# A change to a kernel

A Trainium2 kernel in raw Bass. Each change is traced through the code before it is run; then its result is given, and at the end why.

## The inputs

The reference program's inputs, by name, type and shape:

~~~text
L0_attn_x: float32 [2, 1024, 128]
L0_attn_Wq: float32 [128, 128]
L0_attn_Wk: float32 [128, 128]
L0_attn_Wv: float32 [128, 128]
L0_attn_Wo: float32 [128, 128]
L0_attn_W_down_kv: float32 [128, 32]
L0_attn_W_up_k: float32 [32, 128]
L0_attn_W_up_v: float32 [32, 128]
L0_ffn_router_w: float32 [128, 8]
L0_ffn_w1: float32 [8, 128, 512]
L0_ffn_w2: float32 [8, 512, 128]
L1_attn_attn_norm_w: float32 [128]
L1_attn_Wq: float32 [128, 1024]
L1_attn_Wk: float32 [128, 1024]
L1_attn_Wv: float32 [128, 1024]
L1_attn_Wo: float32 [1024, 128]
L1_attn_attn_out_norm_w: float32 [128]
L1_attn_mlp_norm_w: float32 [128]
L1_attn_Wgate: float32 [128, 512]
L1_attn_Wup: float32 [128, 512]
L1_attn_Wdown: float32 [512, 128]
L1_ffn_router_w: float32 [8, 128]
L1_ffn_wg: float32 [8, 128, 512]
L1_ffn_wu: float32 [8, 128, 512]
L1_ffn_wd: float32 [8, 512, 128]
~~~

## The kernel

This version passes the check below. Parts that the changes do not touch are left out, as marked.

~~~python
from contextlib import ExitStack
import numpy as np
import concourse.bass as bass
from concourse import mybir
ALU = mybir.AluOpType
ACT = mybir.ActivationFunctionType
AX = mybir.AxisListType.X
F32 = mybir.dt.float32
BF16 = mybir.dt.bfloat16
I32 = mybir.dt.int32
P = 128
B, S, D = 2, 1024, 128
T = B * S
NT = T // P
SB = S // P
EPS = 1e-5
H0, HD = 16, 8
GH = 4
# ... lines 19 to 21 left out
CLAMP = 10000.0
# ... lines 23 to 27 left out
def load_stack(sp, dram, stack, group, half, loaded):
    for a in range(NPART):
        sp.dma_start(stack[a * NPART * HD:(a + 1) * NPART * HD, half, 0, :, :],
                     dram["parts"][0, half, group, a, :, :, :].unsqueeze(0).to_broadcast([NPART, HD, GH, S])
                     ).then_inc(loaded, 16)
    keys = dram["parts"][1, half, group, :, :, :, :].rearrange("k r h t -> (k r) h t")
    sp.dma_start(stack[0:KR, half, 1, :, :], keys.unsqueeze(0).to_broadcast([NPART, NPART * HD, GH, S])).then_inc(loaded, 16)
def host_constants():
    i = np.arange(S, dtype=np.float32)
    p = np.arange(P)
    c = np.float32(-DECAY)
    ramp = np.stack([np.exp(c * i), np.exp(-c * i)]).astype(np.float32)
    u = np.arange(2 * S - P)[None, :] - (S - P) - p[:, None]
    bound = (np.float32(CLAMP) * np.exp(-c * u.astype(np.float32))).astype(np.float32)
    rest = np.where(u > 0, np.exp(2 * c * u.astype(np.float32)), 1.0).astype(np.float32)
    ident = np.eye(P, dtype=np.float32)
    before = (p[:, None] < p[None, :]).astype(np.float32)
    return {
        "c_ramp": np.ascontiguousarray(np.broadcast_to(ramp[None], (P, 2, S))),
        "c_bound": bound, "c_rest": rest, "c_ident": ident, "c_before": before,
# ... lines 48 to 54 stand in the diff
        sb, ps, sem = tools(nc, ctx)
        wq, wk, wv = (sb(n, [P, D]) for n in ("wq", "wk", "wv"))
        wd, wu = sb("wd", [P, LAT]), sb("wu", [LAT, 2, D])
        wkv, wkv_t, l_t = sb("wkv", [P, D]), sb("wkv_t", [P, D]), sb("l_t", [LAT, P])
        w_qk, w_val = sb("w_qk", [P, 2, D]), sb("w_val", [P, D])
        ramp = sb("ramp", [P, 2, S])
        raw = sb("raw", [P, 2, T])
        full = sb("full", [P, 2, T])
        left = sb("left", [P, 2, T])
        parts = sb("parts", [P, 4, NPART, T], BF16)
        ones, extent, limits = sb("ones", [P, 1]), sb("extent", [P, 4]), sb("limits", [1, 8])
        bank = [ps(f"setup{i}", [P, 512]) for i in range(8)]
# ... lines 67 to 75 left out
        x_tok, x_t, ident, v_src = mem["x_tok"], mem["x_t"], mem["ident"], mem["v_src"]
        block = ctx.enter_context(nc.Block())
# ... lines 78 to 81 left out
        def _(sp):
            sp.dma_start(ident[:, :], io["c_ident"]).then_inc(x_in[0], 16)
# ... lines 84 to 180 left out
        def _(pool):
            pool.memset(stack0[64:96, :, 1, :, :].bitcast(F32), TWO_ONES).then_inc(rows_set, 1)
# ... lines 183 to 233 left out
def tools(nc, ctx, last=False):
# ... lines 235 to 241 left out
    def sb(name, shape, dt=F32):
        return ctx.enter_context(nc.sbuf_tensor(f"{name}_{stage}", shape, dt))
    def ps(name, shape, dt=F32):
        return ctx.enter_context(nc.psum_tensor(f"{name}_{stage}", shape, dt))
    def sem(name):
        taken.append(ctx.enter_context(nc.semaphore(f"{name}_{stage}")))
        return taken[-1]
# ... lines 249 to 260 left out
def attention_scores(nc, mem, dram):
    with ExitStack() as ctx:
        sb, ps, sem = tools(nc, ctx)
        NU = SB * GH + SB // 2
        HALF = S // 2
        NA = SB * GH * 2
# ... lines 267 to 271 left out
        top = sb("top", [P, 2, GH, SB, 2])
# ... lines 273 to 282 left out
        rest, ident, v_src, o_src = mem["rest"], mem["ident"], mem["v_src"], mem["o_src"]
# ... lines 284 to 291 left out
        scored, exped, masked, mask_late = sem("scored"), sem("exped"), sem("masked"), sem("mask_late")
        weighted, o_copied, o_turned, o_inv, o_done = sem("weighted"), sem("o_copied"), sem("o_turned"), sem("o_inv"), sem("o_done")
        block = ctx.enter_context(nc.Block())
# ... lines 295 to 609 left out
def attention_general(nc, mem, dram, io):
    with ExitStack() as ctx:
        sb, ps, sem = tools(nc, ctx)
        queries, keys = sb("queries", [P, S], BF16), sb("keys", [P, S], BF16)
        bound, low, rest = sb("bound", [P, 2 * S - P]), sb("low", [P, 2 * S - P]), mem["rest"]
        raw, clean, number = sb("raw", [P, S]), sb("clean", [P, S]), sb("number", [P, S], I32)
        prob, prob_t = sb("prob", [P, S]), sb("prob_t", [P, S])
        top, neg, denom, inv = (sb(n, [P, 1]) for n in ("top", "neg", "denom", "inv"))
        score, turned_ps, out_ps = ps("score", [P, S]), ps("turned", [P, S]), ps("out", [P, HD])
        loaded, tables, set_up, scored, steps, maxed, exped, turned, t_copied, weighted, done = (
            sem(n) for n in ("loaded", "tables", "set_up", "scored", "steps", "maxed", "exped", "turned", "t_copied",
                             "weighted", "done"))
        ident, v_src, o_src = mem["ident"], mem["v_src"], mem["o_src"]
        passed = sem("passed")
        block = ctx.enter_context(nc.Block())
# ... lines 625 to 639 left out
        def _(sp):
            with general(sp):
                sp.dma_start(bound[:, :], io["c_bound"]).then_inc(tables, 16)
                sp.wait_ge(tables, 16)
                with sp.Fori(0, NG) as g:
                  with sp.Fori(0, GH) as h:
                    hold(sp, done, g * (GH * SB) + h * SB + 1)
                    for a in range(NPART):
                        sp.dma_start(queries[a * NPART * HD:(a + 1) * NPART * HD, :],
                                     parts[0, 0, g, a, :, h, :].unsqueeze(0).to_broadcast([NPART, HD, S])).then_inc(loaded, 16)
                    sp.dma_start(keys[0:KR, :], parts[1, 0, g, :, :, h, :].rearrange("k r t -> (k r) t")
                                 .unsqueeze(0).to_broadcast([NPART, NPART * HD, S])).then_inc(loaded, 16)
# ... lines 652 to 674 left out
        def _(act):
            def body(g, h, shift, n):
                hold(act, maxed, n + 1)
                act.activation(prob[:, :], clean[:, :], ACT.Exp, bias=neg[:, 0:1], accum_out=denom[:, 0:1]).then_inc(exped, 1)
            with general(act):
                head_tiles(act, body)
        @block.vector
        def _(dve):
            def body(g, h, shift, n):
                base = n * STEPS
                def step(k, ins):
                    ins.then_inc(steps, 1)
                    hold(dve, steps, base + k)
                hold(dve, scored, n + 1)
                dve.tensor_copy(raw[:, :], score[:, :]).then_inc(steps, 1)
                def at(table):
# ... lines 691 to 699 left out
                dve.tensor_scalar(neg[:, :], top[:, :], -1.0, None, ALU.mult).then_inc(maxed, 1)
# ... lines 701 to 705 left out
                dve.tensor_scalar(o_heads[:, g, h, (SB - 1) - shift, :], out_ps[:, :], inv[:, 0:1], None, ALU.mult).then_inc(done, 1)
            with general(dve):
                dve.wait_ge(tables, 16)
                dve.tensor_scalar(low[:, :], bound[:, :], -1.0, None, ALU.mult).then_inc(set_up, 1)
                dve.wait_ge(set_up, 1)
                dve.sem_inc(done, 1)
                head_tiles(dve, body)
class Steps:
    def __init__(self, eng, semaphore):
        self.eng, self.semaphore, self.done = eng, semaphore, 0
    def __call__(self, *instructions):
# ... lines 717 to 719 left out
        self.eng.wait_ge(self.semaphore, self.done)
def statistics(dve, mem, step, tiles):
    step(*[dve.bn_stats(mem["stats"][:, t, :], mem["y"][:, t, :]) for t in tiles])
    step(*[dve.bn_aggr(mem["mv"][:, t, :], mem["stats"][:, t, :]) for t in tiles])
def attention_output(nc, mem, io):
    with ExitStack() as ctx:
        sb, ps, sem = tools(nc, ctx)
        wo, a_t = sb("wo", [P, D]), sb("a_t", [P, 2, 512])
        o_tok, ordered = sb("o_tok", [P, NT, D]), sem("ordered")
        turned_ps = [ps(f"turned_ps{i}", [P, 512]) for i in range(2)]
        out_ps = [ps(f"attn_ps{i}", [P, 512]) for i in range(2)]
        loaded, turned, copied, projected, added = (sem(n) for n in ("wo_in", "turned", "copied", "projected", "added"))
        stat_steps = sem("stat_steps")
        ident, o_src, x, y = mem["ident"], mem["o_src"], mem["x_tok"], mem["y"]
        block = ctx.enter_context(nc.Block())
# ... lines 735 to 742 stand in the diff
            for c in range(NT // 4 + 1):
                if c < NT // 4:
                    pe.wait_ge(ordered, c + 1)
                    if c >= 2:
                        pe.wait_ge(copied, c - 1)
                    for k in range(4):
                        last = pe.transpose(turned_ps[c % 2][:, k * P:(k + 1) * P], o_tok[:, 4 * c + k, :], ident[:, :])
                    last.then_inc(turned, 1)
                if c:
                    n = c - 1
                    pe.wait_ge(copied, n + 1)
                    if n >= 2:
                        pe.wait_ge(added, n - 1)
# ... lines 756 to 760 left out
        def _(act):
            for c in range(NT // 4):
                act.wait_ge(turned, c + 1)
                if c >= 2:
                    act.wait_ge(projected, c - 1)
                act.copy(a_t[:, c % 2, :], turned_ps[c % 2][:, :]).then_inc(copied, 1)
        @block.vector
        def _(dve):
# ... lines 769 to 773 left out
            for c in range(NT // 4):
                dve.wait_ge(projected, c + 1)
                dve.tensor_tensor(y[:, 4 * c:4 * c + 4, :], x[:, 4 * c:4 * c + 4, :],
                                  out_ps[c % 2][:, :].rearrange("p (t d) -> p t d", d=D), ALU.add).then_inc(added, 1)
                dve.wait_ge(added, c + 1)
                statistics(dve, mem, step, range(4 * c, 4 * c + 4))
def layer_norm(nc, mem, out=None, io=None, weight=None):
    with ExitStack() as ctx:
        sb, ps, sem = tools(nc, ctx)
        mv = mem["mv"]
        var, std, inv = sb("var", [P, NT]), sb("std", [P, NT]), sb("inv", [P, NT])
        bank = [ps(f"norm_ps{i}", [P, 512]) for i in range(4)]
        steps, var_in, std_in, normed = sem("ln_steps"), sem("var_in"), sem("std_in"), sem("normed")
        turned, copied, stored, w_in = sem("ln_turned"), sem("ln_copied"), sem("ln_stored"), sem("ln_w_in")
        x, y, ident = mem["x_tok"], mem["y"], mem["ident"]
# ... lines 789 to 794 left out
        block = ctx.enter_context(nc.Block())
        @block.vector
        def _(dve):
# ... lines 798 to 805 left out
            for t in range(NT):
                dve.tensor_scalar(x[:, t, :], y[:, t, :], mv[:, t, 0:1], inv[:, t:t + 1],
                                  ALU.subtract, ALU.mult).then_inc(normed, 1)
# ... lines 809 to 817 left out
        def _(act):
            act.wait_ge(var_in, 1)
            act.activation(std[:, :], var[:, :], ACT.Sqrt).then_inc(std_in, 1)
            if weight is not None:
                act.wait_ge(var_in, 2)
                act.activation(std2[:, :], mean[:, :], ACT.Sqrt).then_inc(std_in, 1)
            if out is None:
                for c in range(NT // 4):
                    act.wait_ge(turned, c + 1)
                    act.copy(target[:, c * 512:(c + 1) * 512], bank[c][:, :]).then_inc(copied, 1)
        if out is None:
            @block.tensor
            def _(pe):
                for t in range(NT):
                    pe.wait_ge(ready, t + 1)
                    last = pe.transpose(bank[t // 4][:, t % 4 * P:t % 4 * P + P], to_turn[:, t, :], ident[:, :])
                    if t % 4 == 3:
                        last.then_inc(turned, 1)
        if out is not None or weight is not None:
            @block.sync
            def _(sp):
                if weight is not None:
                    sp.dma_start(w_row[:, :], io[weight].rearrange("(a d) -> a d", a=1).to_broadcast([P, D])).then_inc(w_in, 16)
                    sp.wait_ge(w_in, 16)
                    return
                for c in range(4):
                    sp.wait_ge(normed, NT // 4 * (c + 1))
                    sp.dma_start(out.rearrange("b (t p) d -> p (b t) d", p=P)[:, 4 * c:4 * c + 4, :],
                                 x[:, 4 * c:4 * c + 4, :]).then_inc(stored, 16)
                sp.wait_ge(stored, 64)
E = 8
C0 = T // E
# ... lines 850 to 855 stand in the diff
    rows = E * cap
    table, far = mem[f"slots{layer}"], float(4 * T)
    with ExitStack() as ctx:
# ... lines 859 to 938 stand in the diff
                act.copy(rows_x[k][:, :, 0:D], x[:, :, :]).then_inc(numbered, 1)
        def wide(a):
            return a.unsqueeze(2).to_broadcast([P, NT, E])
        def tiles(a):
            return a.unsqueeze(1).to_broadcast([P, NT, E])
# ... lines 944 to 1049 stand in the diff
                for t in range(NT):
                    pool.indirect_dma_start(table[:, :], bass.IndirectOffsetOnAxis(out_index[k][:, t:t + 1], 0),
                                            rows_x[k][:, t, :], None, bounds_check=rows - 1, oob_is_err=False).then_inc(sent, 16)
            pool.wait_ge(sent, 16 * NT * K)
BITS = 30
def expert_names(layer):
    return (("w1", "w2"), ("wg", "wu", "wd"))[layer]
def load_expert_weights(sp, mem, io, layer):
    names = expert_names(layer)
    up, down, loaded = mem["up_w"], mem["down_w"], mem[f"weights_in{layer}"]
    for j, name in enumerate(names[:-1]):
        sp.dma_start(up[:, j, :, :], io[f"L{layer}_ffn_{name}"].rearrange("e d f -> d e f")).then_inc(loaded, 16)
    sp.dma_start(down[:, :, :], io[f"L{layer}_ffn_{names[-1]}"].rearrange("e (c p) d -> p (e c) d", p=P)).then_inc(loaded, 16)
def experts(nc, mem, io, layer):
    cap = (C0, C1)[layer]
    F, FC = F0, F0 // P
    ups = len(expert_names(layer)) - 1
    tiles = E * cap // P
    chunks = tiles // 4
    K = 1 + layer
    def pieces(e):
        at = e * cap
        while at < (e + 1) * cap:
            end = min((at // P + 1) * P, (e + 1) * cap)
            yield at // P, at % P, at % P + end - at
            at = end
    with ExitStack() as ctx:
        sb, ps, sem = tools(nc, ctx)
# ... lines 1078 to 1081 left out
        turn_ps = [ps(f"xturn_ps{i}", [P, 512]) for i in range(2)]
# ... lines 1083 to 1085 left out
        turned, t_copied, upped, h_in, downed, out_in = (sem(n) for n in ("xturned", "t_copied", "upped", "h_in", "downed", "out_in"))
        acted_in = sem("acted_in")
        ident = mem["ident"]
        w_up, w_down = mem["up_w"], mem["down_w"]
        table, results = mem[f"slots{layer}"], mem[f"results{layer}"]
        block = ctx.enter_context(nc.Block())
        @block.sync
        def _(sp):
            for c in range(chunks):
                sp.dma_start(rows_in[:, 4 * c:4 * c + 4, :],
                             table[4 * c * P:(4 * c + 4) * P, :].rearrange("(k p) d -> p k d", p=P)).then_inc(r_in[c], 16)
            if layer == 0:
                load_linear_weights(sp, mem, io)
            for c in range(chunks):
                sp.wait_ge(r_in[c], 16)
        @block.gpsimd
        def _(pool):
            for t in range(tiles):
                pool.wait_ge(out_in, ((t + 1) * P - 1) // cap + 1)
                pool.wait_ge(r_in[t // 4], 16)
                pool.indirect_dma_start(results[:, :], bass.IndirectOffsetOnAxis(rows_in[:, t, D:RW].bitcast(I32), 0),
                                        rows_out[:, t, :], None, bounds_check=K * T - 1, oob_is_err=False
                                        ).then_inc(mem[f"returned{layer}"], 16)
            pool.wait_ge(mem[f"returned{layer}"], 16 * tiles)
        @block.tensor
        def _(pe):
# ... lines 1112 to 1118 left out
            def up(e, c):
# ... lines 1120 to 1128 left out
            def down(e, k):
                found = list(pieces(e))
                if k < len(found):
                    tile, a, b = found[k]
                    at = tile * P + a - e * cap
# ... lines 1134 to 1168 left out
        def _(dve):
            def rows(c):
# ... lines 1171 to 1194 left out
def combine(nc, mem, io, layer):
    K = 1 + layer
    with ExitStack() as ctx:
        sb, ps, sem = tools(nc, ctx)
        got = [sb(f"got{k}", [P, NT, D]) for k in range(K)]
        loaded = [sem(f"got_in{c}") for c in range(NT // 4)]
        summed, stat_steps = sem("summed"), sem("stat_steps")
        x, y, gate = mem["x_tok"], mem["y"], mem["gate"]
        folding = weight_folding(mem, sb, ps, sem) if layer == 0 else None
        block = ctx.enter_context(nc.Block())
        @block.sync
        def _(sp):
            for c in range(NT // 4):
                for k in range(K):
                    rows = mem[f"results{layer}"][k * T + 4 * c * P:k * T + (4 * c + 4) * P, :]
                    sp.dma_start(got[k][:, 4 * c:4 * c + 4, :], rows.rearrange("(t p) d -> p t d", p=P)).then_inc(loaded[c], 16)
# ... lines 1211 to 1226 left out
            def _(pe):
                fold_weights_products(pe, mem, folding)
            @block.scalar
            def _(act):
                fold_weights_copies(act, mem, folding)
H1 = 8
NC1 = S // P
def rms_norm(nc, mem, io, weight):
    with ExitStack() as ctx:
        sb, ps, sem = tools(nc, ctx)
        w_row = sb("w_row", [P, D])
        square, mean, std, inv = (sb(n, [P, NT]) for n in ("square", "mean", "std", "inv"))
        bank = [ps(f"rms_ps{i}", [P, 512]) for i in range(4)]
        loaded, steps, var_in, std_in, normed, turned, copied = (
            sem(n) for n in ("rms_loaded", "rms_steps", "rms_var", "rms_std", "rms_normed", "rms_turned", "rms_copied"))
        y, h_tok, h_t, ident, mv = mem["y"], mem["h_tok"], mem["h_t"], mem["ident"], mem["mv"]
        block = ctx.enter_context(nc.Block())
        @block.sync
        def _(sp):
            sp.dma_start(w_row[:, :], io[weight].rearrange("(a d) -> a d", a=1).to_broadcast([P, D])).then_inc(loaded, 16)
            sp.wait_ge(loaded, 16)
        @block.vector
        def _(dve):
            step = Steps(dve, steps)
            step(dve.tensor_tensor(square[:, :], mv[:, :, 0], mv[:, :, 0], ALU.mult))
            step(dve.tensor_scalar(square[:, :], square[:, :], EPS, None, ALU.add))
            dve.tensor_tensor(mean[:, :], square[:, :], mv[:, :, 1], ALU.add).then_inc(var_in, 1)
            dve.wait_ge(std_in, 1)
            step(dve.reciprocal(inv[:, :], std[:, :]))
            dve.wait_ge(loaded, 16)
            for t in range(NT):
                dve.scalar_tensor_tensor(h_tok[:, t, :], y[:, t, :], inv[:, t:t + 1], w_row[:, :],
                                         ALU.mult, ALU.mult).then_inc(normed, 1)
        @block.scalar
        def _(act):
            act.wait_ge(var_in, 1)
            act.activation(std[:, :], mean[:, :], ACT.Sqrt).then_inc(std_in, 1)
            for c in range(NT // 4):
                act.wait_ge(turned, c + 1)
                act.copy(h_t[:, c * 512:(c + 1) * 512], bank[c][:, :]).then_inc(copied, 1)
        @block.tensor
        def _(pe):
            for t in range(NT):
                pe.wait_ge(normed, t + 1)
                last = pe.transpose(bank[t // 4][:, t % 4 * P:t % 4 * P + P], h_tok[:, t, :], ident[:, :])
                if t % 4 == 3:
                    last.then_inc(turned, 1)
def load_linear_weights(sp, mem, io):
    loaded = mem["linear_in"]
# ... lines 1276 to 1282 left out
    fold["turn_ps"] = [ps(f"wturn_ps{i}", [P, 3, P]) for i in range(2)]
# ... lines 1284 to 1289 left out
def fold_weights_products(pe, mem, fold):
    turn_ps, fold_ps, turned_w = fold["turn_ps"], fold["fold_ps"], fold["turned_w"]
# ... lines 1292 to 1308 left out
def fold_weights_copies(act, mem, fold):
    a_w, vm_w = mem["a_w"], mem["vm_w"]
    for h in range(H1 + 1):
        if h < H1:
            act.wait_ge(fold["turned"], h + 1)
            if h >= 2:
                act.wait_ge(fold["folded"], h - 1)
            act.copy(fold["turned_w"][:, h % 2, :, :], fold["turn_ps"][h % 2][:, :, :]).then_inc(fold["t_copied"], 1)
        if h:
# ... lines 1318 to 1321 left out
            act.copy(vm_w[:, g, D:2 * D], fold["fold_ps"][g % 2][:, 1, :]).then_inc(fold["f_copied"], 1)
def linear_attention(nc, mem, io):
    with ExitStack() as ctx:
        sb, ps, sem = tools(nc, ctx)
# ... lines 1326 to 1333 left out
        mean, std, inv = sb("o_mean", [P, 2, H1]), sb("o_std", [P, 2, H1]), sb("o_inv", [P, 2, H1])
        heads = sb("heads", [P, H1, D])
        total = sb("heads_sum", [P, D])
        work = [ps(f"work{i}", [P, 4, P]) for i in range(4)]
        outs = [ps(f"outs{i}", [P, 2, 2 * D]) for i in range(4)]
        loaded, set_up, staged = sem("la_loaded"), sem("la_set"), sem("staged")
        q_done, q_copied, s_done, s_copied = sem("q_done"), sem("q_copied"), sem("s_done"), sem("s_copied")
        m_done, m_copied, g_done, g_copied = sem("m_done"), sem("m_copied"), sem("g_done"), sem("g_copied")
        o_done, squared, steps, root_in, root_out, scaled, y_in = (
            sem(n) for n in ("la_o", "squared", "la_steps", "root_in", "root_out", "la_scaled", "y_in"))
        x, y, h_t, h_tok, a_w, vm_w = (mem[n] for n in ("x_tok", "y", "h_t", "h_tok", "a_w", "vm_w"))
        block = ctx.enter_context(nc.Block())
        HH = H1 // 2
        STEPS = 6
        def summed_at(n):
            return n * STEPS + 1
        @block.sync
        def _(sp):
            sp.dma_start(causal[:, :], io["c_causal"]).then_inc(loaded, 16)
            sp.dma_start(mem["w_gate"][:, :], io["L1_attn_Wgate"]).then_inc(mem["mlp_in"], 16)
# ... lines 1354 to 1359 stand in the diff
            for n in range(NT):
                c = n % 2
                if n >= 2:
                    pool.wait_ge(o_done, n - 1)
                pool.tensor_copy(chunk_t[c][:, :], h_t[:, n * P:(n + 1) * P]).then_inc(staged, 1)
                pool.tensor_copy(chunk_k[c][:, :], h_tok[:, n, :]).then_inc(staged, 1)
# ... lines 1366 to 1490 left out
def gated_mlp(nc, mem, io):
    FC = F0 // P
    with ExitStack() as ctx:
        sb, ps, sem = tools(nc, ctx)
# ... lines 1495 to 1498 left out
        upped, acted_in, h_in, downed, added = (sem(n) for n in ("m_upped", "m_acted", "m_h", "m_downed", "m_added"))
# ... lines 1500 to 1502 left out
        block = ctx.enter_context(nc.Block())
# ... lines 1504 to 1529 left out
        def _(act):
            for n in range(NB * FC):
                act.wait_ge(upped, n + 1)
                if n >= 2:
                    act.wait_ge(h_in, n - 1)
                act.activation(acted[:, n % 2, :], up_ps[n % 2][0][:, :], ACT.Silu).then_inc(acted_in, 1)
        @block.vector
        def _(dve):
            step = Steps(dve, stat_steps)
            dve.tensor_tensor(y[:, :, :], y[:, :, :], x[:, :, :], ALU.add).then_inc(around, 1)
            dve.wait_ge(around, 1)
            for b in range(NB + 1):
# ... lines 1542 to 1547 left out
                        dve.tensor_tensor(hidden[:, b % 2, c, :], acted[:, n % 2, :], up_ps[n % 2][1][:, :], ALU.mult).then_inc(h_in, 1)
                if b:
                    dve.wait_ge(downed, b)
                    dve.tensor_tensor(y[:, 4 * b - 4:4 * b, :], y[:, 4 * b - 4:4 * b, :], down_ps[(b - 1) % 2][:, :, :], ALU.add).then_inc(added, 1)
                    dve.wait_ge(added, b)
# ... lines 1553 to 1559 stand in the diff
            "clamps": sb("clamps", [1, 1], I32),
            "slots0": nc.dram_tensor("slots0", (E * C0, RW), F32, kind="Internal").ap(),
            "slots1": nc.dram_tensor("slots1", (E * C1, RW), F32, kind="Internal").ap(),
            "results0": nc.dram_tensor("results0", (T, D), F32, kind="Internal").ap(),
            "results1": nc.dram_tensor("results1", (2 * T, D), F32, kind="Internal").ap(),
# ... lines 1565 to 1572 left out
        mem.update(stats=sb("stats", [P, NT, 6]), mv=sb("mv", [P, NT, 2]))
        with ExitStack() as layer:
            sb, ps, sem = tools(nc, layer)
            mem.update(v_src=sb("v_src", [P, NG, SB, 32]), o_src=sb("o_src", [P, NG, SB, 32]), rest=sb("rest", [P, 2 * S - P]))
            with ExitStack() as scores:
                sb0, _, _ = tools(nc, scores)
                mem["stack0"] = sb0("stack0", [P, 2, 2, GH, S], BF16)
                attention_setup(nc, mem, dram, io)
                attention_scores(nc, mem, dram)
# ... lines 1582 to 1587 stand in the diff
            experts(nc, mem, io, 0)
            mem.update(a_w=sb("a_w", [P, H1, D]), vm_w=sb("vm_w", [P, H1, 2 * D]))
            combine(nc, mem, io, 0)
            mem.update(h_tok=sb("h_tok", [P, NT, D]), h_t=sb("h_t", [P, T]))
            layer_norm(nc, mem, io=io, weight="L1_attn_attn_norm_w")
            with ExitStack() as linear:
                sb, ps, sem = tools(nc, linear)
                mem.update(w_gate=sb("w_gate", [P, F0]), w_up=sb("w_up", [P, F0]), w_down=sb("w_down", [P, F0 // P, D]))
# ... lines 1596 to 1609 left out
    arrays, io = {}, {}
# ... lines 1611 to 1613 left out
        io[name] = nc.dram_tensor(f"in_{name}_dram", a.shape, _mybir.dt.from_np(a.dtype), kind="ExternalInput").ap()
# ... lines 1615 to 1618 left out
~~~

## The check

Each version is built for the chip and then run in the instruction-level simulator with its race detector on. The run must end, and the outputs must be finite and agree with the reference within bounds. A version can fail by a data race, a semaphore race, a deadlock, NaN or inf, wrong values, a read of memory that it has not written, or a refusal by the build. The simulator fills memory that was never written with NaN and refuses most reads of bytes that still belong to an earlier tile. The race detector takes semaphore waits and drains, with what follows from them, as order. Queue order serves between TensorE's matmuls and transposes, except in the row-tile case below; on another engine it does not order a compute instruction's write after an earlier compute instruction's read, whatever the distance. It also counts as data races, when nothing orders them, two engines on one PSUM bank and 32-partition quadrant, reads included; two matmuls from different row tiles of one tiling mode into one bank and quadrant; and two Pool instructions in which different Q7 cores both read or both write the same 16 partitions, the cores being counted from each operand's start partition. A wait on an engine's compute instruction covers its earlier compute instructions. Most reads of SBUF or PSUM bytes last written under another tensor's name are refused, padding included.

## Change 1, to the kernel above

~~~diff
--- before.py
+++ after.py
@@ -48,7 +48,11 @@
         "c_causal": (p[:, None] <= p[None, :]).astype(np.float32),
         "c_order": np.ascontiguousarray(np.broadcast_to(np.arange(E, 0, -1, dtype=np.float32), (P, E))),
         "c_token": (np.arange(NT, dtype=np.int32)[None, :] * P + p[:, None].astype(np.int32)),
-        "c_number": np.ascontiguousarray(np.broadcast_to(np.arange(E, dtype=np.float32), (P, E))),
+        "c_start": np.ascontiguousarray(np.broadcast_to(
+            np.arange(E, dtype=np.float32)[None, None, :] * np.array([C0, C1], np.float32)[:, None, None], (P, 2, NT, E))),
+        "c_same": (p[:, None] % E == p[None, :] % E).astype(np.float32),
+        "c_steps": np.ascontiguousarray(np.broadcast_to(
+            (np.arange(4)[None, :] << (BITS - 2 - 2 * np.arange(BITS // 2))[:, None]).astype(np.int32), (P, BITS // 2, 4))),
     }
 def attention_setup(nc, mem, dram, io):
     with ExitStack() as ctx:
@@ -735,8 +739,16 @@
         @block.sync
         def _(sp):
             sp.dma_start(wo[:, :], io["L0_attn_Wo"]).then_inc(loaded, 16)
+            load_route_constants(sp, mem, io)
+            clear_tables(sp, mem, 0)
             load_expert_weights(sp, mem, io, 0)
             sp.wait_ge(loaded, 16)
+            sp.wait_ge(mem["route_in"], ROUTE_LOADS)
+        @block.gpsimd
+        def _(pool):
+            pool.memset(mem["router0"][:, E:32], 0.0).then_inc(mem["router_set"], 1)
+            pool.memset(mem["empty"][:, :, 0:D], 0.0).then_inc(mem["empty_set"], 1)
+            pool.memset(mem["empty"][:, :, D:RW].bitcast(I32), 4 * T).then_inc(mem["empty_set"], 1)
         @block.tensor
         def _(pe):
             pe.wait_ge(loaded, 16)
@@ -850,6 +862,33 @@
 C1 = int(1.25 * T / E)
 F0 = F1 = 512
 RW = D + 1
+def route_constants(nc, mem, io, sb, sem):
+    mem.update(before_f=sb("before_f", [P, P]), same_f=sb("same_f", [P, P]), order=sb("order", [P, E]),
+               starts=sb("starts", [P, 2, NT, E]), token=sb("token", [P, NT], I32), bits=sb("bits", [P, BITS // 2, 4], I32),
+               router0=sb("router0", [P, 32]), router_e=sb("router_e", [E, D]),
+               empty=sb("empty", [P, 4, RW]))
+    mem["route_in"], mem["empty_set"] = sem("route_in"), sem("empty_set")
+    mem["cleared"] = [sem(f"cleared{i}") for i in range(2)]
+    mem["router_set"] = sem("router_set")
+def load_route_constants(sp, mem, io):
+    loaded = mem["route_in"]
+    for name, tile in (("c_before", "before_f"), ("c_same", "same_f"), ("c_order", "order"), ("c_starts", "starts"),
+                       ("c_token", "token"), ("c_steps", "bits"), ("L1_ffn_router_w", "router_e")):
+        source = io["c_start"] if name == "c_starts" else io[name]
+        sp.dma_start(mem[tile][:], source).then_inc(loaded, 16)
+    sp.dma_start(mem["router0"][:, 0:E], io["L0_ffn_router_w"]).then_inc(loaded, 16)
+ROUTE_LOADS = 8 * 16
+def clear_tables(sp, mem, layer):
+    rows, K = E * (C0, C1)[layer], 1 + layer
+    sp.wait_ge(mem["empty_set"], 2)
+    for r in range(0, rows, 4 * P):
+        sp.dma_start(mem[f"slots{layer}"][r:r + 4 * P, :].rearrange("(p k) d -> p k d", k=4),
+                     mem["empty"][:, :, :]).then_inc(mem["cleared"][layer], 16)
+    for r in range(0, K * T, 4 * P):
+        sp.dma_start(mem[f"results{layer}"][r:r + 4 * P, :].rearrange("(p k) d -> p k d", k=4),
+                     mem["empty"][:, :, 0:D]).then_inc(mem["cleared"][layer], 16)
+def clears(layer):
+    return 16 * ((E * (C0, C1)[layer] + (1 + layer) * T) // (4 * P))
 def route(nc, mem, io, layer):
     K = 1 + layer
     cap = (C0, C1)[layer]
@@ -859,80 +898,85 @@
         sb, ps, sem = tools(nc, ctx)
         def cube(name, dt=F32):
             return sb(name, [P, NT, E], dt)
-        router = sb("router", [P, E])
-        router_e = sb("router_e", [E, D])
-        before, ones = sb("before", [P, P], BF16), sb("ones", [P, P], BF16)
-        before_f = sb("before_f", [P, P])
-        order, number = sb("order", [P, E]), sb("number", [P, E])
-        logit, e_x, same, ranked, left = cube("logit"), cube("e_x"), cube("same"), cube("ranked"), cube("left")
+        router = mem["router0"] if layer == 0 else sb("router", [P, 32])
+        before, ones, alike = sb("before", [P, P], BF16), sb("ones", [P, P], BF16), sb("alike", [P, P], BF16)
+        order, starts = mem["order"], mem["starts"]
+        logit_t = sb("logit_t", [P, 512])
+        e_x, same, ranked, left = cube("e_x"), cube("same"), cube("ranked"), cube("left")
         pick = [cube(f"pick{k}") for k in range(K)]
         picked_b = cube("picked_b", BF16)
-        total, total2, place, prod = cube("total"), cube("total2"), cube("place"), cube("prod")
+        place, prod = cube("place"), cube("prod")
         kept = cube("kept")
         mx, mx2, denom, inv, prob1, prob2, tie = (sb(n, [P, NT]) for n in ("mx", "mx2", "denom", "inv", "prob1", "prob2", "tie"))
-        slot, own, is_kept, at, out_at = (sb(n, [P, NT]) for n in ("slot", "own", "is_kept", "at", "out_at"))
+        out_at = [sb(f"out_at{k}", [P, NT]) for k in range(K)]
         out_index = [sb(f"out_index{k}", [P, NT], I32) for k in range(K)]
-        gate = mem["gate"]
-        token = sb("token", [P, NT], I32)
+        gate, token = mem["gate"], mem["token"]
         rows_x = [sb(f"rows_x{k}", [P, NT, RW]) for k in range(K)]
-        empty = sb("empty", [P, 4, RW])
-        weight, above = cube("weight"), cube("above", BF16)
-        found, cand, added = sb("found", [P, E], I32), sb("cand", [P, 3, E], I32), sb("added", [P, E], I32)
-        reach, counts, holds = sb("reach", [P, 3, NT, E], BF16), sb("counts", [P, 3, E], BF16), sb("holds", [P, 3, E])
-        count, room, fit = sb("count", [P, E], BF16), sb("room", [P, E]), cube("fit")
-        logit_ps = ps("logit_ps", [P, NT, E])
-        turn_ps = ps("turn_ps", [P, 512])
-        place_ps, total_ps, count_ps = ps("place_ps", [P, NT, E]), ps("total_ps", [P, NT, E]), ps("count_ps", [P, 3, E])
-        cleared, numbered = sem("rt_cleared"), sem("rt_numbered")
-        loaded, zeroed, set_up, routed, steps, exp_in, exped = (
-            sem(n) for n in ("rt_loaded", "rt_zeroed", "rt_set", "rt_routed", "rt_steps", "rt_exp_in", "rt_exped"))
+        weight, weight_t, above = cube("weight"), sb("weight_t", [P, P]), cube("above", BF16)
+        found, cand, held = sb("found", [P, 1], I32), sb("cand", [P, 4], I32), sb("held", [P, 4])
+        reach, counts = sb("reach", [P, 3, P], BF16), sb("counts", [P, 4], BF16)
+        bound_t, fit = sb("bound_t", [P, P]), cube("fit", BF16)
+        logit_ps, turn_ps = ps("logit_ps", [P, 512]), ps("turn_ps", [P, 4, 4, 32])
+        place_ps = [ps(f"place_ps{n}", [P, NT, E]) for n in range(2)]
+        weight_ps, count_ps, bound_ps = ps("weight_ps", [P, P]), ps("count_ps", [P, 4]), ps("bound_ps", [P, NT, E])
+        numbered, tables_set = sem("rt_numbered"), sem("rt_tables")
+        routed, steps, exp_in, exped = (sem(n) for n in ("rt_routed", "rt_steps", "rt_exp_in", "rt_exped"))
         cum_in, cum_out, count_in, count_out, index_in = (
             sem(n) for n in ("cum_in", "cum_out", "count_in", "count_out", "index_in"))
+        router_in, logits_in, weight_in, weight_out, bound_in, bound_out = (
+            sem(n) for n in ("router_in", "logits_in", "weight_in", "weight_out", "bound_in", "bound_out"))
+        above_in = sem("above_in")
         sent = mem[f"sent{layer}"]
         turned = sem("rt_turned")
         x, x_t, ident = mem["x_tok"], mem["x_t"], mem["ident"]
         block = ctx.enter_context(nc.Block())
-        @block.sync
-        def _(sp):
-            sp.dma_start(before_f[:, :], io["c_before"]).then_inc(loaded, 16)
-            sp.dma_start(order[:, :], io["c_order"]).then_inc(loaded, 16)
-            sp.dma_start(number[:, :], io["c_number"]).then_inc(loaded, 16)
-            sp.dma_start(token[:, :], io["c_token"]).then_inc(loaded, 16)
-            if layer == 0:
-                sp.dma_start(router[:, :], io["L0_ffn_router_w"]).then_inc(loaded, 16)
-            else:
-                sp.dma_start(router_e[:, :], io["L1_ffn_router_w"]).then_inc(loaded, 16)
-            sp.wait_ge(set_up, 2)
-            for r in range(0, rows, 4 * P):
-                sp.dma_start(table[r:r + 4 * P, :].rearrange("(p k) d -> p k d", k=4), empty[:, :, :]).then_inc(zeroed, 16)
-            for r in range(0, K * T, 4 * P):
-                sp.dma_start(mem[f"results{layer}"][r:r + 4 * P, :].rearrange("(p k) d -> p k d", k=4),
-                             empty[:, :, 0:D]).then_inc(cleared, 16)
-            sp.wait_ge(zeroed, 16 * (rows // (4 * P)))
-            sp.wait_ge(cleared, 16 * (K * T // (4 * P)))
+        logit = turn_ps[:, :, :, 0:E].rearrange("p j c e -> p c j e")
+        def grouped(a):
+            return a.rearrange("p (c j) e -> p c j e", c=4)
         @block.tensor
         def _(pe):
-            pe.wait_ge(loaded, 80)
+            pe.wait_ge(mem["route_in"], ROUTE_LOADS)
+            pe.wait_ge(mem["router_set"], 1)
             if layer == 1:
-                pe.transpose(turn_ps[:, 0:E], router_e[:, :], ident[0:E, 0:E]).then_inc(turned, 1)
-                pe.wait_ge(steps, 1)
-            for t in range(NT):
-                last = pe.matmul(logit_ps[:, t, :], x_t[:, t * P:(t + 1) * P], router[:, :], start=True, stop=True)
+                pe.transpose(bound_ps[:, 0, :], mem["router_e"][:, :], ident[0:E, 0:E]).then_inc(turned, 1)
+                pe.wait_ge(router_in, 2)
+            for c in range(4):
+                last = pe.matmul(logit_ps[32 * c:32 * c + 32, :], router[:, :], x_t[:, c * 512:(c + 1) * 512],
+                                 start=True, stop=True)
             last.then_inc(routed, 1)
-            def cumulate(n):
-                pe.wait_ge(cum_in, n + 1)
-                pe.matmul(place_ps[:, :, :], before[:, :], picked_b[:, :, :], start=True, stop=True)
-                pe.matmul(total_ps[:, :, :], ones[:, :], picked_b[:, :, :], start=True, stop=True).then_inc(cum_out, 1)
+            pe.wait_ge(logits_in, 1)
+            for j in range(4):
+                last = pe.transpose(turn_ps[:, j, :, :], logit_t[:, j * P:(j + 1) * P], ident[:, :])
+            last.then_inc(routed, 1)
+            def cumulate(n, last):
+                pe.matmul(place_ps[n][:, :, :], before[:, :], picked_b[:, :, :], start=True, stop=False)
+                for t in range(NT - 1):
+                    done = pe.matmul(place_ps[n][:, t + 1:NT, :], ones[:, :],
+                                     picked_b[:, t, :].unsqueeze(1).to_broadcast([P, NT - 1 - t, E]),
+                                     start=False, stop=last and t == NT - 2)
+                return done
+            pe.wait_ge(tables_set, 3)
             if layer == 1:
+                pe.wait_ge(weight_in, 1)
+                pe.transpose(weight_ps[:, :], weight[:, :, :], ident[:, :]).then_inc(weight_out, 1)
                 for n in range(BITS // 2):
                     pe.wait_ge(count_in, n + 1)
-                    pe.matmul(count_ps[:, :, :], ones[:, :], counts[:, :, :], start=True, stop=True).then_inc(count_out, 1)
-                pe.wait_ge(count_in, BITS // 2 + 1)
-                pe.matmul(count_ps[:, 0, :], ones[:, :], count[:, :], start=True, stop=True).then_inc(count_out, 1)
-            for n in range(1 + layer):
-                cumulate(n)
+                    pe.matmul(count_ps[:, :], alike[:, :], counts[:, :], start=True, stop=True).then_inc(count_out, 1)
+                pe.wait_ge(bound_in, 1)
+                pe.transpose(bound_ps[:, :, :], bound_t[:, :], ident[:, :]).then_inc(bound_out, 1)
+                pe.wait_ge(cum_in, 1)
+                cumulate(0, False)
+                pe.wait_ge(above_in, 1)
+                for t in range(NT):
+                    last = pe.matmul(place_ps[0][:, :, :], ones[:, :], above[:, t, :].unsqueeze(1).to_broadcast([P, NT, E]),
+                                     start=False, stop=(t == NT - 1))
+                last.then_inc(cum_out, 1)
+            pe.wait_ge(cum_in, 1 + layer)
+            cumulate(layer, True).then_inc(cum_out, 1)
         @block.scalar
         def _(act):
+            act.wait_ge(routed, 1)
+            act.copy(logit_t[:, :], logit_ps[:, :]).then_inc(logits_in, 1)
             act.wait_ge(exp_in, 1)
             act.activation(e_x[:, :, :], left[:, :, :], ACT.Exp).then_inc(exped, 1)
             for k in range(K):
@@ -944,106 +988,87 @@
         @block.vector
         def _(dve):
             step = Steps(dve, steps)
-            dve.wait_ge(loaded, 80)
             if layer == 1:
+                dve.memset(router[:, E:32], 0.0).then_inc(router_in, 1)
                 dve.wait_ge(turned, 1)
-                step(dve.tensor_copy(router[:, :], turn_ps[:, 0:E]))
-            dve.memset(empty[:, :, 0:D], 0.0).then_inc(set_up, 1)
-            dve.memset(empty[:, :, D:RW].bitcast(I32), 4 * T).then_inc(set_up, 1)
-            step(dve.memset(ones[:, :], 1.0), dve.tensor_copy(before[:, :], before_f[:, :]))
-            dve.wait_ge(routed, 1)
-            step(dve.tensor_copy(logit[:, :, :], logit_ps[:, :, :]))
-            step(dve.tensor_reduce(mx[:, :], logit[:, :, :], AX, ALU.max))
-            dve.tensor_tensor(left[:, :, :], logit[:, :, :], wide(mx[:, :]), ALU.subtract).then_inc(exp_in, 1)
+                dve.tensor_copy(router[:, 0:E], bound_ps[:, 0, :]).then_inc(router_in, 1)
+            dve.wait_ge(routed, 2)
+            step(dve.tensor_reduce(mx[:, :], logit, AX, ALU.max))
+            dve.tensor_tensor(grouped(left), logit, wide(mx[:, :]).rearrange("p (c j) e -> p c j e", c=4),
+                              ALU.subtract).then_inc(exp_in, 1)
             dve.wait_ge(exped, 1)
             step(dve.tensor_reduce(denom[:, :], e_x[:, :, :], AX, ALU.add), dve.tensor_reduce(mx[:, :], e_x[:, :, :], AX, ALU.max))
-            step(dve.reciprocal(inv[:, :], denom[:, :]))
-            step(dve.tensor_tensor(prob1[:, :], mx[:, :], inv[:, :], ALU.mult))
-            def first_of(values, top, to):
-                step(dve.tensor_tensor(same[:, :, :], values, wide(top), ALU.is_equal))
+            def first_of(values, top, to, also=()):
+                step(dve.tensor_tensor(same[:, :, :], values, wide(top), ALU.is_equal), *also)
                 step(dve.tensor_tensor(ranked[:, :, :], same[:, :, :], tiles(order[:, :]), ALU.mult))
                 step(dve.tensor_reduce(tie[:, :], ranked[:, :, :], AX, ALU.max))
                 step(dve.tensor_tensor(to[:, :, :], ranked[:, :, :], wide(tie[:, :]), ALU.is_equal))
-            first_of(e_x[:, :, :], mx[:, :], pick[0])
+            first_of(e_x[:, :, :], mx[:, :], pick[0], [dve.reciprocal(inv[:, :], denom[:, :])])
             if layer == 1:
-                step(dve.scalar_tensor_tensor(left[:, :, :], pick[0][:, :, :], -2.0, e_x[:, :, :], ALU.mult, ALU.add))
+                step(dve.scalar_tensor_tensor(left[:, :, :], pick[0][:, :, :], -2.0, e_x[:, :, :], ALU.mult, ALU.add),
+                     dve.tensor_tensor(prob1[:, :], mx[:, :], inv[:, :], ALU.mult))
                 step(dve.tensor_reduce(mx2[:, :], left[:, :, :], AX, ALU.max))
-                first_of(left[:, :, :], mx2[:, :], pick[1])
-                step(dve.tensor_tensor(prob2[:, :], mx2[:, :], inv[:, :], ALU.mult))
+                first_of(left[:, :, :], mx2[:, :], pick[1], [dve.tensor_tensor(prob2[:, :], mx2[:, :], inv[:, :], ALU.mult)])
                 step(dve.tensor_tensor(denom[:, :], prob1[:, :], prob2[:, :], ALU.add))
-                step(dve.tensor_scalar(denom[:, :], denom[:, :], 1e-6, None, ALU.add))
+                step(dve.tensor_scalar(denom[:, :], denom[:, :], 1e-6, None, ALU.add),
+                     dve.tensor_tensor(same[:, :, :], pick[0][:, :, :], pick[1][:, :, :], ALU.add))
                 step(dve.reciprocal(inv[:, :], denom[:, :]))
                 step(dve.tensor_tensor(prob1[:, :], prob1[:, :], inv[:, :], ALU.mult),
                      dve.tensor_tensor(prob2[:, :], prob2[:, :], inv[:, :], ALU.mult))
                 step(dve.tensor_tensor(prod[:, :, :], pick[0][:, :, :], wide(prob1[:, :]), ALU.mult),
-                     dve.tensor_tensor(left[:, :, :], pick[1][:, :, :], wide(prob2[:, :]), ALU.mult),
-                     dve.tensor_tensor(same[:, :, :], pick[0][:, :, :], pick[1][:, :, :], ALU.add))
+                     dve.tensor_tensor(left[:, :, :], pick[1][:, :, :], wide(prob2[:, :]), ALU.mult))
                 step(dve.tensor_tensor(weight[:, :, :], prod[:, :, :], left[:, :, :], ALU.add))
                 step(dve.scalar_tensor_tensor(weight[:, :, :], same[:, :, :], -1.0, weight[:, :, :], ALU.add, ALU.add))
-                step(dve.memset(found[:, :], 0))
+                dve.sem_inc(weight_in, 1)
+                step(dve.memset(found[:, :], 0), dve.memset(counts[:, 0:1], float(P)))
+                dve.wait_ge(weight_out, 1)
+                step(dve.tensor_copy(weight_t[:, :], weight_ps[:, :]))
                 for n in range(BITS // 2):
-                    low = BITS - 2 - 2 * n
-                    step(*[dve.tensor_scalar(cand[:, k, :], found[:, :], (k + 1) << low, None, ALU.bitwise_or)
-                           for k in range(3)])
-                    step(dve.tensor_tensor(
-                        reach[:, :, :, :], weight[:, :, :].unsqueeze(1).to_broadcast([P, 3, NT, E]),
-                        cand[:, :, :].bitcast(F32).unsqueeze(2).to_broadcast([P, 3, NT, E]), ALU.is_ge))
-                    with nc.allow_low_precision(reason="counts up to NT are exact"):
-                        dve.tensor_reduce(counts[:, :, :], reach[:, :, :, :].rearrange("p c t e -> p c e t"),
-                                          AX, ALU.add).then_inc(count_in, 1)
+                    step(dve.tensor_tensor(cand[:, :], found[:, :].to_broadcast([P, 4]), mem["bits"][:, n, :], ALU.bitwise_or))
+                    with nc.allow_low_precision(reason="counts up to P are exact"):
+                        for k in range(1, 4):
+                            last = dve.tensor_scalar(reach[:, k - 1, :], weight_t[:, :], cand[:, k:k + 1].bitcast(F32), None,
+                                                     ALU.is_ge, ALU.add, accum_out=counts[:, k:k + 1])
+                    last.then_inc(count_in, 1)
                     dve.wait_ge(count_out, n + 1)
-                    step(dve.tensor_scalar(holds[:, :, :], count_ps[:, :, :], float(cap), float(1 << low),
-                                           ALU.is_ge, ALU.mult))
-                    with nc.allow_low_precision(reason="up to three times a power of two is exact"):
-                        step(dve.tensor_reduce(added[:, :], holds[:, :, :].rearrange("p c e -> p e c"), AX, ALU.add))
-                    step(dve.tensor_tensor(found[:, :], found[:, :], added[:, :], ALU.bitwise_or))
-                bound = found[:, :].bitcast(F32)
-                step(dve.tensor_tensor(above[:, :, :], weight[:, :, :], tiles(bound), ALU.is_gt),
-                     dve.tensor_tensor(picked_b[:, :, :], weight[:, :, :], tiles(bound), ALU.is_equal))
-                with nc.allow_low_precision(reason="counts up to NT are exact"):
-                    dve.tensor_reduce(count[:, :], above[:, :, :].rearrange("p t e -> p e t"), AX, ALU.add).then_inc(count_in, 1)
-                dve.wait_ge(count_out, BITS // 2 + 1)
-                step(dve.tensor_scalar(room[:, :], count_ps[:, 0, :], -1.0, float(cap), ALU.mult, ALU.add))
+                    step(dve.scalar_tensor_tensor(held[:, :], count_ps[:, :], float(cap), cand[:, :].bitcast(F32),
+                                                  ALU.is_ge, ALU.mult))
+                    step(dve.tensor_reduce(found[:, :].bitcast(F32), held[:, :], AX, ALU.max))
+                dve.tensor_copy(bound_t[:, :], found[:, :].bitcast(F32).to_broadcast([P, P])).then_inc(bound_in, 1)
+                dve.wait_ge(bound_out, 1)
+                dve.tensor_tensor(picked_b[:, :, :], weight[:, :, :], bound_ps[:, :, :], ALU.is_equal).then_inc(cum_in, 1)
+                dve.tensor_tensor(above[:, :, :], weight[:, :, :], bound_ps[:, :, :], ALU.is_gt).then_inc(above_in, 1)
+                dve.wait_ge(cum_out, 1)
+                dve.wait_ge(cum_in, 1)
+                dve.wait_ge(above_in, 1)
+                step(dve.scalar_tensor_tensor(fit[:, :, :], place_ps[0][:, :, :], float(cap), picked_b[:, :, :], ALU.is_lt, ALU.mult))
+                step(dve.tensor_tensor(picked_b[:, :, :], fit[:, :, :], above[:, :, :], ALU.add))
+                dve.sem_inc(cum_in, 1)
+                dve.scalar_tensor_tensor(kept[:, :, :], picked_b[:, :, :], -far, starts[:, 1, :, :], ALU.mult, ALU.add)
+                dve.wait_ge(cum_out, 2)
+                step(dve.tensor_tensor(place[:, :, :], kept[:, :, :], place_ps[1][:, :, :], ALU.add))
             else:
-                step(dve.tensor_copy(picked_b[:, :, :], pick[0][:, :, :]))
-            def earlier(n):
-                dve.sem_inc(cum_in, 1)
-                dve.wait_ge(cum_out, n + 1)
-                step(dve.memset(total[:, 0, :], 0.0), dve.tensor_copy(total[:, 1:NT, :], total_ps[:, 0:NT - 1, :]))
-                a, b, d = total, total2, 1
-                while d < NT:
-                    step(dve.tensor_tensor(b[:, d:NT, :], a[:, d:NT, :], a[:, 0:NT - d, :], ALU.add),
-                         dve.tensor_copy(b[:, 0:d, :], a[:, 0:d, :]))
-                    a, b, d = b, a, 2 * d
-                step(dve.tensor_tensor(place[:, :, :], a[:, :, :], place_ps[:, :, :], ALU.add))
-            earlier(0)
-            if layer == 1:
-                step(dve.tensor_tensor(fit[:, :, :], place[:, :, :], tiles(room[:, :]), ALU.is_lt))
-                step(dve.tensor_tensor(fit[:, :, :], fit[:, :, :], picked_b[:, :, :], ALU.mult))
-                step(dve.tensor_tensor(kept[:, :, :], fit[:, :, :], above[:, :, :], ALU.add))
-                step(dve.tensor_copy(picked_b[:, :, :], kept[:, :, :]))
-                earlier(1)
+                dve.tensor_copy(picked_b[:, :, :], pick[0][:, :, :]).then_inc(cum_in, 1)
+                step(dve.tensor_tensor(prob1[:, :], mx[:, :], inv[:, :], ALU.mult))
+                dve.wait_ge(cum_out, 1)
+                step(dve.tensor_scalar(kept[:, :, :], place_ps[0][:, :, :], float(cap), -far, ALU.is_lt, ALU.mult),
+                     dve.tensor_tensor(place[:, :, :], place_ps[0][:, :, :], starts[:, 0, :, :], ALU.add))
+                step(dve.tensor_tensor(place[:, :, :], place[:, :, :], kept[:, :, :], ALU.add))
             for k in range(K):
                 step(dve.tensor_tensor(prod[:, :, :], pick[k][:, :, :], place[:, :, :], ALU.mult))
-                step(dve.tensor_reduce(slot[:, :], prod[:, :, :], AX, ALU.add))
-                step(dve.tensor_tensor(prod[:, :, :], pick[k][:, :, :], tiles(number[:, :]), ALU.mult))
-                step(dve.tensor_reduce(own[:, :], prod[:, :, :], AX, ALU.add))
-                if layer == 0:
-                    step(dve.tensor_scalar(is_kept[:, :], slot[:, :], float(cap), None, ALU.is_lt))
-                else:
-                    step(dve.tensor_tensor(prod[:, :, :], pick[k][:, :, :], kept[:, :, :], ALU.mult))
-                    step(dve.tensor_reduce(is_kept[:, :], prod[:, :, :], AX, ALU.add))
-                step(dve.tensor_scalar(slot[:, :], slot[:, :], float(cap - 1), None, ALU.min))
-                step(dve.scalar_tensor_tensor(at[:, :], own[:, :], float(cap), slot[:, :], ALU.mult, ALU.add))
-                step(dve.tensor_scalar(out_at[:, :], is_kept[:, :], -far, far, ALU.mult, ALU.add))
-                step(dve.tensor_tensor(out_at[:, :], out_at[:, :], at[:, :], ALU.add))
-                step(dve.tensor_copy(out_index[k][:, :], out_at[:, :]),
-                     dve.tensor_scalar(rows_x[k][:, :, D].bitcast(I32), token[:, :], k * T, None, ALU.add),
-                     dve.tensor_tensor(gate[:, k, :], (prob1, prob2)[k][:, :], is_kept[:, :], ALU.mult))
-                dve.sem_inc(index_in, 1)
+                step(dve.tensor_reduce(out_at[k][:, :], prod[:, :, :], AX, ALU.add))
+                dve.tensor_scalar(out_index[k][:, :], out_at[k][:, :], far, None, ALU.add).then_inc(index_in, 1)
+            for k in range(K):
+                dve.scalar_tensor_tensor(gate[:, k, :], out_at[k][:, :], 0.0, (prob1, prob2)[k][:, :], ALU.is_lt, ALU.mult)
         @block.gpsimd
         def _(pool):
-            pool.wait_ge(zeroed, 16 * (rows // (4 * P)))
+            pool.memset(ones[:, :], 1.0).then_inc(tables_set, 1)
+            pool.tensor_copy(before[:, :], mem["before_f"][:, :]).then_inc(tables_set, 1)
+            pool.tensor_copy(alike[:, :], mem["same_f"][:, :]).then_inc(tables_set, 1)
+            for k in range(K):
+                pool.tensor_scalar(rows_x[k][:, :, D].bitcast(I32), token[:, :], k * T, None, ALU.add).then_inc(tables_set, 1)
+            pool.wait_ge(mem["cleared"][layer], clears(layer))
+            pool.wait_ge(tables_set, 3 + K)
             for k in range(K):
                 pool.wait_ge(index_in, k + 1)
                 pool.wait_ge(numbered, k + 1)
@@ -1354,6 +1379,7 @@
             sp.dma_start(mem["w_up"][:, :], io["L1_attn_Wup"]).then_inc(mem["mlp_in"], 16)
             sp.dma_start(mem["w_down"][:, :, :], io["L1_attn_Wdown"].rearrange("(c p) d -> p c d", p=P)).then_inc(mem["mlp_in"], 16)
             load_expert_weights(sp, mem, io, 1)
+            clear_tables(sp, mem, 1)
             sp.wait_ge(loaded, 16)
         @block.gpsimd
         def _(pool):
@@ -1553,7 +1579,8 @@
                     statistics(dve, mem, step, range(4 * b - 4, 4 * b))
 def two_layers(nc, io, out):
     with ExitStack() as ctx:
-        sb, ps, sem = tools(nc, ctx, last=True)
+        sb, ps, keep = tools(nc, ctx, last=True)
+        sem = keep
         mem = {
             "x_tok": sb("x_tok", [P, NT, D]), "x_t": sb("x_t", [P, T]), "ident": sb("ident", [P, P]),
             "y": sb("y", [P, NT, D]), "gate": sb("gate", [P, 2, NT]),
@@ -1582,6 +1609,7 @@
                 attention_general(nc, mem, dram, io)
             mem.update(up_w=sb("up_w", [P, 2, E, F0]), down_w=sb("down_w", [P, E * F0 // P, D]))
             mem.update({f"w_{n}": sb(f"w_{n}", [P, H1, P]) for n in "qkvo"}, norm_w=sb("norm_w", [P, 1]))
+            route_constants(nc, mem, io, sb, keep)
             attention_output(nc, mem, io)
             layer_norm(nc, mem)
             route(nc, mem, io, 0)
~~~

### Trace

1. The hunks, in order.
- Host constants: `c_number` goes; `c_start` [P,2,NT,E], `c_same` and `c_steps` arrive.
- `attention_output`: SP loads route constants and clears tables; Pool sets `router0[:, E:32]` and `empty`.
- New helpers: `route_constants`, `load_route_constants`, `clear_tables`, `clears`.
- `route` tiles and PSUM: `logit_t`, `weight_t`, `bound_t`, `alike`; `place_ps` becomes two tensors; `weight_ps` and `bound_ps` are new; the block's SP part goes.
- `route` PE: column-tiled router products, transposes, and accumulation in `cumulate`.
- `route` ACT copies `logit_ps`; DVE is rewritten; Pool makes the tables.
- `linear_attention` clears tables for layer 1; `two_layers` calls `route_constants`.

2. Are the loads and clears counted correctly? Seven names plus `router0` give 8 DMAs, so 128, and `ROUTE_LOADS = 8 * 16` agrees. For layer 0, C0 = 256 and rows = 2048, which gives 4 clears of slots and 4 of results; `clears(0)` = 16*(4096/512) = 128. For layer 1, C1 = 320 and rows = 2560, which gives 5 + 8 = 13; `clears(1)` = 16*13. The clears read `empty` only after `sp.wait_ge(mem["empty_set"], 2)`. The scatter waits for `mem["cleared"][layer]`. These agree.

3. Who writes `router0` before the matmuls? The DMA fills columns 0:8 and Pool fills 8:32, which are disjoint. PE waits for `route_in` at 128 and `router_set` at 1. In layer 1, `router` is written by a memset and by a copy from `bound_ps`, and `pe.wait_ge(router_in, 2)` covers both.

4. Do the four router matmuls collide? For c = 0 the output is `logit_ps[0:32, :]`, for c = 3 it is `[96:128, :]`: one 2 KiB bank, four quadrants. The operands span all 128 rows, so these are column tiles and not row tiles; the Trainium skill's PSUM page lets different column tiles use one bank. The last increment covers the earlier matmuls, since matmuls complete in program order. ACT copies after `routed` 1, and the transposes follow `logits_in`. Row 32c+e of block j becomes `turn_ps[p, j, c, e]` for token c*512+j*128+p, so t = 4c+j. The view `"p j c e -> p c j e"` gives exactly that order.

5. Is the first DVE read legal? `mx` is [P,16] and `logit` reduces to [P,4,4], with equal element counts; whether the builder insists on equal ranks is not shown. The subtract has one PSUM input and one SBUF input, with shapes grouped alike.

6. Do the place sums come out? `before` opens the group with `start=True` over all 16 tiles. At t = 0 the sum of tile 0 is added to tiles 1:16; at t = 7 to tiles 8:16; at t = 14 to tile 15 alone. This is the exclusive prefix. In layer 1 `above` adds its total to every tile, so `place_ps[0] < cap` is the tie rule. `place_ps[1]` is a separate tensor opened by its own `start=True`.

7. Layer 0 on DVE: `picked_b` increments `cum_in` to 1, and `cumulate(0, True)` raises `cum_out` to 1. `kept` and `place` are issued in one `step(...)`, which ends in `self.eng.wait_ge(self.semaphore, self.done)`; the final add therefore reads settled bytes. `prob1` is stepped before `gate` reads it. `first_of(..., [dve.reciprocal(...)])` issues the reciprocal first, its `denom` input having been stepped. Each `out_at[k]` is stepped before `out_index` and `gate` read it.

8. The binary search in layer 1. Partition of `weight_t` is t*8+e, and `alike` sums partitions with equal p % 8. `counts[:, 0]` = 128 sums over 16 partitions to 2048, at least 320, so candidate 0 always holds. For n = 0 the step is 0..3 << 28, for n = 7 it is << 14, and for n = 14 it is << 0; the largest pattern is 0x3fffffff, a finite float. `counts` and `reach` are rewritten in the next trip only after `count_out` n+1, which follows `count_in` n+1 and hence the earlier DVE writes. `cand`, `held` and `found` are each stepped.

9. The tail of layer 1, line by line. `picked_b` raises `cum_in` to 1 and `above` raises `above_in` to 1. PE sums and raises `cum_out` to 1. DVE waits for `cum_out`, `cum_in` and `above_in`, then steps `fit` and the new `picked_b`; PE has finished with the old `picked_b`. Then `dve.sem_inc(cum_in, 1)` makes 2.

10. Next comes `dve.scalar_tensor_tensor(kept[:, :, :], picked_b[:, :, :], -far, starts[:, 1, :, :], ALU.mult, ALU.add)`, with no `.then_inc` and outside `step`. Then `dve.wait_ge(cum_out, 2)`, and then `place` = `kept` + `place_ps[1]`. What orders the read of `kept` after its write? The increment that makes `cum_out` 2 needs only `pe.wait_ge(cum_in, 1 + layer)`, that is `cum_in` at 2. That was raised by the `sem_inc` issued before `kept`, so PE may finish with the write of `kept` still in flight. The last `steps` wait also precedes it. No drain stands between, and no other DVE instruction does.

11. Could queue order serve instead? The Trainium skill's VectorE page says the per-instruction DRAIN does not make a same-engine read-after-write safe, and that such a read needs a semaphore; the wait on `cum_out` is handled by the sequencer and carries nothing about `kept`. The detector takes waits and drains as order. The pair is therefore a write and a read of all 512 bytes per partition of `kept` that nothing orders, on every schedule.

12. Remaining places. Pool's `ones`, `before` and `alike` are guarded by `tables_set` 3; the integer column of `rows_x` by `3 + K`. The scatter waits `index_in` and `numbered`. Seven PSUM tensors fit eight banks if each takes one. `prod` is rewritten for k = 1 only after a stepped reduce. The SBUF total cannot be formed from the printed lines.

13. Weighing. Layer 0 looks ordered throughout. In layer 1 the unordered write and read of `kept` is certain from the printed lines; the values themselves would probably be right in the simulator, so the detector's report is what would appear. The unequal ranks in the first reduce are only a possible build refusal. The forecast is a data race on `kept`.

Verdict before the run: it fails with a data race (chance of passing: 7 in 100).

### Result

The version failed with a data race.

~~~text
RaceCondition: Single-core race (core 0)
READ(kept_9398) without proper synchronization with prior op WRITE(kept_9398) which is DVE instruction #1691, but this READ is only synchronized with DVE instructions through #1690.
Prior Instruction I-9731 : DVE TensorScalarPtr out=[dt.float32@kept_9398_set:[[128, 128], [1, 128]]] in=[dt.bfloat16@picked_b_9398_set:[[128, 128], [1, 128]], -8192, dt.float32@starts_50_set+128:[[256, 128], [1, 128]]] op0=AluOpType.mult reverse0=False op1=AluOpType.add reverse1=False apply_transpose=False is_tensor_scalar_addr=False is_scalar_tensor_tensor=True is_tensor_tensor_scan=False negate_second_output=False 
Current Instruction I-9733 : DVE TensorTensor wait:S[cum_out_9398]>=2 out=[dt.float32@place_9398_set:[[128, 128], [1, 128]]] in=[dt.float32@kept_9398_set:[[128, 128], [1, 128]], dt.float32@place_ps1_9398_set:[[128, 128], [1, 128]]] op=AluOpType.add  update:S[rt_steps_9398]++1
~~~

## Trying a fix

Step 10 found this fault. The unsynchronized write of `kept_9398` is DVE instruction #1691, `I-9731`, whose `-8192` is `-far`; the reader is `I-9733`, with its wait for `cum_out` at 2. DVE order reaches only #1690. The repair must make DVE wait for the write's own completion; `step` does so.

~~~diff
--- before.py
+++ after.py
@@ -1045,5 +1045,5 @@
                 step(dve.tensor_tensor(picked_b[:, :, :], fit[:, :, :], above[:, :, :], ALU.add))
                 dve.sem_inc(cum_in, 1)
-                dve.scalar_tensor_tensor(kept[:, :, :], picked_b[:, :, :], -far, starts[:, 1, :, :], ALU.mult, ALU.add)
+                step(dve.scalar_tensor_tensor(kept[:, :, :], picked_b[:, :, :], -far, starts[:, 1, :, :], ALU.mult, ALU.add))
                 dve.wait_ge(cum_out, 2)
                 step(dve.tensor_tensor(place[:, :, :], kept[:, :, :], place_ps[1][:, :, :], ALU.add))
~~~

The write of `kept` now raises `steps`, and DVE waits for that count before it adds `kept` to `place_ps[1]`. The preceding `sem_inc` still releases PE, so no circular wait arises, and no printed PE line of `route` now waits on `steps`. No tile is added. The other printed DVE reads in this tail follow a step or a counted wait. The remaining risk is a later fault in the scatter or the unprinted lines. Chance of passing: 90 in 100.

The patched version passed the check.

The run confirms that the added wait removes the race and that no second fault lay behind it in the check; the patched version was not run on a chip. The patch cures the fault: DVE now waits for the write itself. It keeps the early `sem_inc`, so PE may still work while `kept` is written; the only order added is the one the read needs. No other printed place needed mending.

## Why change 1 failed

The deciding rule is on the Trainium skill's VectorE page: the pipeline flush after a DVE instruction does not make a same-engine read-after-write safe. Before the change, `kept` was written inside `step(...)`, whose wait protected the reads that followed.

On a chip the hazard is real by that page. PE runs 16 matmuls between the increment and `cum_out` 2, so `kept` has likely landed by then, but nothing guarantees it.

The trace in hindsight. Steps 10 and 11 decided it, and both hold.

The result settles step 5's doubt about unequal ranks and step 12's unformed SBUF total, since the program was built and run. The patched version, one wrapped line away, also bears out the checks of layer 0, the search and the clears within the simulator. Step 13's remark that the values would probably be right was a guess: the failing run stopped at the race, so it does not test it.

To carry over. When a VectorE instruction reads what an earlier one wrote, check that a wait or a drain orders the read after that write has completed. The wait may be on the write, on a later compute instruction of the same engine, or on another engine's reply to either. A reply to an increment issued before the write says nothing of the write.
